# A change to a kernel

A Trainium2 kernel in raw Bass. Each change is traced through the code before it is run; then its result is given, and at the end why.

## The inputs

From the reference program:

~~~python
kernel_name = 'mk_hybrid_d1_jaxref_r8_6f90a3'
~~~

The reference program's inputs, by name, type and shape:

~~~text
L0_attn_a_x: float32 [4, 1024, 128]
L0_attn_a_w_attn: float32 [256, 128]
L0_attn_a_b_attn: float32 [256]
L0_attn_a_w_k2: float32 [128, 128]
L0_attn_a_b_k2: float32 [128]
L0_attn_a_w_proj: float32 [128, 128]
L0_attn_a_b_proj: float32 [128]
L0_attn_b_W_in: float32 [128, 512]
L0_attn_b_conv_w: float32 [256, 1, 4]
L0_attn_b_conv_b: float32 [256]
L0_attn_b_W_x: float32 [256, 96]
L0_attn_b_W_dt: float32 [64, 256]
L0_attn_b_b_dt: float32 [256]
L0_attn_b_A_log: float32 [256, 16]
L0_attn_b_D: float32 [256]
L0_attn_b_W_out: float32 [256, 128]
L0_ffn_sw1: float32 [128, 256]
L0_ffn_sw2: float32 [128, 256]
L0_ffn_sw3: float32 [256, 128]
L0_ffn_ew1: float32 [8, 128, 256]
L0_ffn_ew2: float32 [8, 128, 256]
L0_ffn_ew3: float32 [8, 256, 128]
L0_ffn_rw: float32 [128, 8]
L0_ffn_rb: float32 [8]
~~~

## The kernel

This version passes the check below. Parts that the changes do not touch are left out, as marked.

~~~python
from contextlib import ExitStack
import concourse.bass as bass
from concourse import mybir
ALU = mybir.AluOpType
ACT = mybir.ActivationFunctionType
AX = mybir.AxisListType
F32 = mybir.dt.float32
BF16 = mybir.dt.bfloat16
I32 = mybir.dt.int32
P = 128
B, T, D = 4, 1024, 128
N = B * T
HEADS, HD = 16, 8
GH = 4
GPB = HEADS // GH
GROUPS = B * GPB
BLK = T // P
PARTS = 3
COMBOS = PARTS * PARTS
KROWS = COMBOS * HD
# ... lines 21 to 24 left out
UNIT = 512
UPT = UNIT // P
ds = bass.ds
class Mem:
    def __init__(self, nc, ctx, stage):
        self.nc, self.ctx, self.stage, self.sems = nc, ctx, stage, []
    def sb(self, name, shape, dt=F32):
        return self.ctx.enter_context(self.nc.sbuf_tensor(f"{self.stage}_{name}", shape, dt))
    def ps(self, name, shape, dt=F32):
        return self.ctx.enter_context(self.nc.psum_tensor(f"{self.stage}_{name}", shape, dt))
    def sem(self, name):
        self.sems.append(self.ctx.enter_context(self.nc.semaphore(f"{self.stage}_{name}")))
        return self.sems[-1]
# ... lines 38 to 43 left out
    def pair(self, name):
        return [self.sem(f"{name}{k}") for k in range(2)]
class Turns:
    def __init__(self, eng, name, strides, room=4, first=0):
        self.eng = eng
        self.kept = {s: eng.alloc_register(f"{name}_turn_x{s}") for s in strides}
        self.scratch = [eng.alloc_register(f"{name}_value{n}") for n in range(room)]
        self.held = {}
        for s, r in self.kept.items():
            eng.reg_mov(r, s * first)
    def step(self):
        self.held = {}
        for s, r in self.kept.items():
            self.eng.reg_add(r, r, s)
    def at(self, stride, c):
        if c == 0:
            return self.kept[stride]
        if (stride, c) in self.held:
            return self.held[stride, c]
        if len(self.held) == len(self.scratch):
            r = self.held.pop(next(iter(self.held)))
        else:
            r = self.scratch[len(self.held)]
        self.held[stride, c] = r
        self.eng.reg_add(r, self.kept[stride], c)
        return r
class Linear:
    def __init__(self, turns, i, a=1, b=0):
        self.turns, self.i, self.a, self.b = turns, i, a, b
    def __mul__(self, n):
        return Linear(self.turns, self.i, self.a * n, self.b * n)
    def __add__(self, n):
        return Linear(self.turns, self.i, self.a, self.b + n)
    def __sub__(self, n):
        return self + -n
def now(v):
    return v.turns.at(v.a, v.b) if isinstance(v, Linear) else v
def constants(nc, m, dram):
    c = {}
    c["ident"] = m.sb("ident", [P, P])
# ... lines 84 to 86 left out
    c["strict"] = m.sb("strict", [P, GH, P])
    c["same_head"] = m.sb("same_head", [P, P])
    zrow = m.sb("zrow", [1, D])
    filled, made, zero_stored = m.sem("filled"), m.sem("made"), m.sem("zero_stored")
    with nc.Block() as block:
        @block.gpsimd
        def _(pool):
# ... lines 94 to 108 left out
            for d in range(HD):
                nc.gpsimd.affine_select(out=heads, in_=heads, compare_op=ALU.not_equal, fill=1.0, base=-GH * d,
                                        pattern=[[-GH * HD, GPB], [-1, GH], [0, HD]], channel_multiplier=1).then_inc(made, 1)
                pool.wait_ge(made, 6 + d)
        @block.sync
        def _(sp):
            sp.wait_ge(filled, 7)
            sp.dma_start(dram["xn"][N:N + 1, :], zrow[:]).then_inc(zero_stored, 16)
            sp.wait_ge(zero_stored, 16)
    return c
def project(nc, dram, c, a):
    with ExitStack() as ctx:
        m = Mem(nc, ctx, "proj")
        wrow = m.sb("wrow", [P, 3, P])
        wT = m.sb("wT", [P, 3, P])
        brow = m.sb("brow", [1, 3, P])
# ... lines 125 to 127 left out
        x = [m.sb(f"x{k}", [P, UPT, D]) for k in range(2)]
        stats = m.sb("stats", [P, UPT, 6])
        mv = [m.sb(f"mv{k}", [P, UPT, 2]) for k in range(2)]
        veps = m.sb("veps", [P, UPT])
        power = m.sb("power", [P, UPT])
        rstd = [m.sb(f"rstd{k}", [P, UPT]) for k in range(2)]
        xn = [m.sb(f"xn{k}", [P, UPT, D]) for k in range(2)]
# ... lines 135 to 142 stand in the diff
        w_loaded, w_turned, w_ready = m.sem("w_loaded"), m.sem("w_turned"), m.sem("w_ready")
        bias_ready, ones_ready = m.sem("bias_ready"), m.sem("ones_ready")
        veps_ready, passed = m.pair("veps"), m.sem("passed")
        x_loaded, stat, mean, rstd_ready, xn_ready = (m.pair(n) for n in ("x_loaded", "stat", "mean", "rstd", "xn_ready"))
        vp_ready, xT_made, xT_ready, mm_done = (m.pair(n) for n in ("vp_ready", "xT_made", "xT_ready", "mm_done"))
        q_ready, k_ready, ka_ready, qa_ready = (m.pair(n) for n in ("q_ready", "k_ready", "ka_ready", "qa_ready"))
        part1, rest1, part2, part3 = (m.pair(n) for n in ("part1", "rest1", "part2", "part3"))
        xn_stored, vp_stored, f_stored, parts_stored = (m.pair(n) for n in ("xn_st", "vp_st", "f_st", "parts_st"))
        def unit_of(t, i, k):
            at = ds(i * T + k * UNIT, UNIT) if not isinstance(i, int) else slice(i * T + k * UNIT, i * T + (k + 1) * UNIT)
# ... lines 153 to 155 left out
        with nc.Block() as block:
            @block.sync
            def _(sp):
                sp.dma_start(wrow[:, 0:2, :], a["w_attn"].rearrange("(j p) d -> p j d", p=P)).then_inc(w_loaded, 16)
                sp.dma_start(wrow[:, 2, :], a["w_k2"]).then_inc(w_loaded, 16)
                sp.dma_start(brow[:, 0:2, :], a["b_attn"].rearrange("(o j p) -> o j p", o=1, p=P)).then_inc(w_loaded, 16)
                sp.dma_start(brow[:, 2, :], a["b_k2"].rearrange("(o p) -> o p", o=1)).then_inc(w_loaded, 16)
                for k in range(2):
                    sp.dma_start(x[k][:], a["x"][k * UNIT:(k + 1) * UNIT, :].rearrange("(j p) d -> p j d", p=P)).then_inc(x_loaded[k], 16)
                def stores(i, k, more):
                    sp.wait_ge(xn_ready[k], i * UPT + UPT)
                    sp.dma_start(unit_of(dram["xn"], i, k), xn[k][:]).then_inc(xn_stored[k], 16)
                    if more:
                        sp.dma_start(x[k][:], unit_of(a["x"], i + 1, k)).then_inc(x_loaded[k], 16)
                    sp.wait_ge(vp_ready[k], i + 1)
                    sp.dma_start(unit_of(dram["vp"], i, k), vp[k][:].rearrange("p j h d -> p j (h d)")).then_inc(vp_stored[k], 16)
                def store_parts(i, k):
                    for s in range(PARTS):
                        sp.wait_ge((part1, part2, part3)[s][k], i + 1)
# ... lines 175 to 190 left out
            def _(dve):
                dve.wait_ge(w_loaded, 64)
                for j in range(3):
                    nc.vector.tensor_copy(bperm[:, j, :].rearrange("p (g d h) -> p g d h", g=GPB, h=GH),
                                          brow[:, j, :].rearrange("p (g h d) -> p g d h", g=GPB, h=GH)).then_inc(w_ready, 1)
                dve.wait_ge(w_turned, 1)
                nc.vector.tensor_copy(bias[:], psw[:, 3 * P:3 * P + 3]).then_inc(w_ready, 1)
                for j in range(3):
                    nc.vector.tensor_copy(wT[:, j, :].rearrange("p (g d h) -> p g d h", g=GPB, h=GH),
                                          psw[:, j * P:(j + 1) * P].rearrange("p (g h d) -> p g d h", g=GPB, h=GH)).then_inc(w_ready, 1)
                dve.wait_ge(w_ready, 7)
                nc.vector.tensor_scalar(sbias[:, 1:2], bias[:, 1:2], 1.0, None, ALU.mult).then_inc(bias_ready, 1)
                nc.vector.tensor_scalar(sbias[:, 0:1], bias[:, 0:1], SCALE, None, ALU.mult).then_inc(bias_ready, 1)
                nc.vector.tensor_scalar(sbias[:, 2:3], bias[:, 2:3], SCALE * 0.02, None, ALU.mult).then_inc(bias_ready, 1)
                def means(i, k):
                    dve.wait_ge(x_loaded[k], i * 16 + 16)
# ... lines 207 to 213 left out
                    dve.sem_inc(passed, 1)
                    for j in range(UPT):
                        nc.vector.bn_aggr(mv[k][:, j, :], stats[:, j, :]).then_inc(mean[k], 1)
                def normalise(i, k):
                    dve.wait_ge(rstd_ready[k], i + 1)
                    dve.wait_ge(xT_made[k], i)
                    dve.wait_ge(vp_ready[k], i)
                    dve.wait_ge(xn_stored[k], i * 16)
                    for j in range(UPT):
                        nc.vector.tensor_scalar(xn[k][:, j, :], x[k][:, j, :], mv[k][:, j, 0:1], rstd[k][:, j:j + 1],
                                                ALU.subtract, ALU.mult).then_inc(xn_ready[k], 1)
                def split_first(i, k):
# ... lines 226 to 239 stand in the diff
                with dve.Fori(0, B - 1) as i:
                    for k in range(2):
                        normalise(*ahead(i, k))
                        means(i + 1, k)
                        split_first(i, k)
                normalise(B - 1, 1)
                for k in range(2):
                    split_first(B - 1, k)
            @block.tensor
            def _(pe):
                pe.wait_ge(w_loaded, 64)
                for j in range(3):
                    turned = nc.tensor.transpose(psw[:, j * P:(j + 1) * P], wrow[:, j, :], c["ident"][:])
                pe.wait_ge(w_ready, 3)
                for j in range(3):
                    turned = nc.tensor.matmul(psw[:, 3 * P + j:3 * P + j + 1],
                                              bperm[:, j, :],
                                              c["ident"][0:1, 0:1], start=True, stop=True)
                turned.then_inc(w_turned, 1)
                pe.wait_ge(w_ready, 7)
                with pe.Fori(0, B) as i:
                    for k in range(2):
                        pe.wait_ge(xn_ready[k], i * UPT + UPT)
                        pe.wait_ge(xT_ready[k], i)
                        for j in range(UPT):
                            turned = nc.tensor.transpose(psx[k][:, j * P:(j + 1) * P], xn[k][:, j, :], c["ident"][:])
# ... lines 266 to 269 left out
                        pe.wait_ge(ka_ready[1 - k], i + k)
# ... lines 271 to 342 left out
STACKS = 4
RING = 4
SROWS = KROWS + PARTS
def rows_of(u):
    ch, j = UNITS[u]
    at = max(j * P, ch * QW)
# ... lines 349 to 360 left out
    for half in range(2):
# ... lines 362 to 368 left out
ROWT = row_tiles()
# ... lines 370 to 375 left out
def slot_costs():
# ... lines 377 to 380 left out
    for s, (u, heads) in enumerate(STEPS):
        half = len(heads) // 2 * rows_of(u)[1]
# ... lines 383 to 387 left out
    total, at, out = sum(cost[q] for q in slots), 0, {}
    for q in slots:
        at += cost[q]
        done = sum(len(v) for v in out.values())
# ... lines 392 to 412 left out
RPP = len(ORDER)
# ... lines 414 to 425 left out
def nth(g, x):
    if not isinstance(g, int):
        return g * RPP + (FIRST - 1 + x + 1)
    before = sum(kept(p, q) for p in range(g) for q in range(RPP))
# ... lines 430 to 435 left out
def attention(nc, dram, c):
    with ExitStack() as ctx:
        m = Mem(nc, ctx, "attn")
        qs = [m.sb(f"qs{k}", [SROWS, GH, T], BF16) for k in range(STACKS)]
        ks = [m.sb(f"ks{k}", [SROWS, GH, T], BF16) for k in range(STACKS)]
# ... lines 441 to 455 left out
        filled, passed, ones_ready, ones_stored = (m.sem(n) for n in ("filled", "passed", "ones_ready", "ones_st"))
        q_loaded, k_loaded = ([m.sem(f"{n}{k}") for k in range(STACKS)] for n in ("q_ld", "k_ld"))
        v_loaded, v_wide = m.pair("v_ld"), m.sem("v_wide")
# ... lines 459 to 464 left out
        split = [dram["parts"][q * PARTS:(q + 1) * PARTS].rearrange("s b (g d h) t -> (b g) s d (h t)", g=GPB, h=GH) for q in range(2)]
        yar = dram["yar"].rearrange("g (c j p) n -> g c p j n", c=2, p=P)
        def load_stack(sp, g, k):
            for s in range(PARTS):
                at = s * PARTS * HD
                sp.dma_start(ks[k][at:at + PARTS * HD], split[1][g]).then_inc(k_loaded[k], 16)
                sp.dma_start(qs[k][at:at + PARTS * HD],
                             split[0][g, s].unsqueeze(0).broadcast_to([PARTS, HD, GH * T])).then_inc(q_loaded[k], 16)
# ... lines 473 to 479 left out
        def row_tile(k, n, loads, bank, free):
# ... lines 481 to 485 left out
            blk, half, heads, w = ROWT[n]
# ... lines 487 to 507 left out
                done = nc.tensor.transpose(ps_rows[bank][:, b * P:(b + 1) * P], o[ch][:, b * P:(b + 1) * P], c["ident"][:])
# ... lines 509 to 540 left out
        def max_tile(g, n, bank, nth_done):
# ... lines 542 to 544 left out
            blk, half, heads, w = ROWT[n]
# ... lines 546 to 634 left out
        def widen(pool, g, k, loads):
            pool.wait_ge(v_loaded[k % 2], now(loads * 16))
            if not isinstance(g, int) or g >= 2:
                pool.wait_ge(pv_done, now((g - 1) * UPG))
            pool.sem_inc(passed, 1)
            nc.gpsimd.tensor_copy(vw[k % 2][:, :, :, 0:HD + 1].rearrange("p j h n -> p (j h) n"),
                                  vc[k % 2][:].rearrange("p j (h n) -> p (j h) n", h=GH)).then_inc(v_wide, 1)
# ... lines 642 to 664 left out
        with nc.Block() as block:
# ... lines 666 to 731 left out
            def _(act):
                act_group(act, 0, 0, False)
                turns = Turns(act, "attn_act", ATTN_STRIDES)
                with act.Fori(0, rounds) as turn:
                    i = Linear(turns, turn)
                    for k in range(4):
                        act_group(act, i * 4 + (k + 1), (k + 1) % 4, True)
                    turns.step()
# ... lines 740 to 743 left out
            def _(pool):
                for k in range(2):
                    nc.gpsimd.memset(vw[k][:], 0.0).then_inc(filled, 1)
                pool.wait_ge(filled, 2)
                widen(pool, 0, 0, 1)
                pool_group(pool, 0, 0, True, 1)
                turns = Turns(pool, "attn_pool", ATTN_STRIDES)
                with pool.Fori(0, rounds) as turn:
                    i = Linear(turns, turn)
                    for k in range(4):
                        pool_group(pool, i * 4 + (k + 1), (k + 1) % 4, True, i * 2 + ((k + 2) // 2 + 1))
                    turns.step()
                for g in range(GROUPS - 3, GROUPS):
# ... lines 757 to 964 stand in the diff
TILES_IN = N // P
SUB = 2
ROWS = SUB * P
TILES_EX = TOP * N // ROWS + EXPERTS
REGION = N + ROWS
EW = 2 * HIDDEN + HC * D
IDLE = EXPERTS * REGION
FULL = TOP * N // ROWS
ROWS_EX = IDLE + (TILES_EX - FULL) * ROWS
PADS = EXPERTS + TILES_EX - FULL
XROW = D + 2
TOKEN, GATE = D, D + 1
PADROW = TOP * N
# ... lines 978 to 981 left out
def unit_no(i, k):
    return slice(i * 2 + k, i * 2 + k + 1) if isinstance(i, int) else ds(i * 2 + k, 1)
def past(s, n):
    return not isinstance(s, int) or s >= n
def ffn(nc, dram, c, a, stage, src, dst):
    with ExitStack() as ctx:
# ... lines 988 to 993 left out
        w_loaded = m.sem("w_ld")
# ... lines 995 to 999 left out
def route(nc, dram, c, a, stage, src, w, w_loaded, count, t):
    with ExitStack() as ctx:
# ... lines 1002 to 1004 left out
        ones, before = m.sb("ones", [P, P], BF16), m.sb("before", [P, P], BF16)
# ... lines 1006 to 1009 left out
        xn = [m.sb(f"xn{k}", [P, TOP, UPT, XROW]) for k in range(2)]
# ... lines 1011 to 1031 left out
        s_loaded, ready, passed, counted = m.sem("s_ld"), m.sem("ready"), m.sem("passed"), m.sem("counted")
        x_loaded, xr_loaded, xT_made, stored = m.pair("x_ld"), m.pair("xr_ld"), m.sem("xT_made"), m.pair("stored")
# ... lines 1034 to 1124 left out
                done = nc.tensor.transpose(ps_x[:, j * P:(j + 1) * P], xn[k][:, 0, j, 0:D], c["ident"][:])
# ... lines 1126 to 1217 left out
                nc.vector.tensor_copy(before[:], c["strict"][:, 0, :]).then_inc(ready, 1)
# ... lines 1219 to 1337 left out
def make_table(nc, dve, t, count, step_dve, tabled):
    tiles, tilesi, ends, starts, onesv = t["tiles"], t["tilesi"], t["ends"], t["starts"], t["onesv"]
    tile, enum, begun, over, mine, rows, idle = (t[n] for n in ("tile", "enum", "begun", "over", "mine", "rows", "idle"))
    eid, first, at_expert, firsti = t["eid"], t["first"], t["at_expert"], t["firsti"]
# ... lines 1342 to 1367 left out
def run_experts(nc, dram, c, stage, w, w_loaded, t, base, base_loaded):
    with ExitStack() as ctx:
# ... lines 1370 to 1380 left out
        step, passed = m.sem("step"), m.sem("passed")
# ... lines 1382 to 1465 left out
                            done = nc.tensor.transpose(ps_x[q % 2][:, j * P:(j + 1) * P], x[q][:, j, 0:D], c["ident"][:])
# ... lines 1467 to 1515 left out
        y_loaded = [m.sem(f"y_ld{u}") for u in range(units)]
# ... lines 1517 to 1544 left out
def routing_scratch(nc, m, dram, stages):
    for name, shape, dt in (("ex", (ROWS_EX, XROW), F32), ("ey", (PADROW + PADS * ROWS, D), F32), ("base", (N, D), F32)):
        dram[name] = nc.dram_tensor(f"{name}_dram", shape, dt).ap()
# ... lines 1548 to 1551 left out
CH = INNER // P
# ... lines 1553 to 1559 left out
def scan(nc, dram, c, a, kept, dst):
    with ExitStack() as ctx:
        m = Mem(nc, ctx, "ssm")
        win, wconv = m.sb("win", [P, 2 * INNER]), m.sb("wconv", [P, TAPS, INNER])
        half = [m.sb(f"half{n}", [P, UPT, D]) for n in range(TOP)]
# ... lines 1565 to 1573 left out
        xn, xr = m.sb("xn", [P, UPT, D]), m.sb("xr", [P, UPT, D])
# ... lines 1575 to 1593 left out
        ps_y = [m.ps(f"ps_y{ch}", [P, UNIT]) for ch in range(CH)]
        w_loaded, w_ready, filled, passed, passed_sp, a_ready = (m.sem(n) for n in ("w_ld", "w_ready", "filled", "passed", "passed_sp", "a_ready"))
        x_loaded, stat, mean, veps_ready, rstd_ready, xn_ready = (m.pair(n) for n in ("x_ld", "stat", "mean", "veps", "rstd", "xn"))
# ... lines 1597 to 1602 left out
        dbx_done, scan_done, hc_done, y_done = (m.pair(n) for n in ("dbx", "scan", "hc", "y_done"))
# ... lines 1604 to 1615 left out
                done = nc.tensor.transpose(ps_m[:, j * P:(j + 1) * P], xn[:, j, :], c["ident"][:])
# ... lines 1617 to 1762 left out
                nc.tensor.matmul(ps_y[ch][:], c["ident"][:], hc[ch][r % 2][:], start=r == 0, stop=r == STATES - 1).then_inc(y_done[k], 1)
# ... lines 1764 to 1778 left out
        def core_dve(dve, i, k, n):
# ... lines 1780 to 1789 left out
            for ch in range(CH):
# ... lines 1791 to 1793 left out
                if k == 0:
                    state, start = h0[ch][:, n, :], 0.0
                else:
# ... lines 1797 to 1800 left out
                    state, start = h1[ch][:, n % 2, :], h0[ch][:, n, UNIT - 1:UNIT]
                nc.vector.tensor_tensor_scan(state, decay[ch][n % 2][:], ps_d[ch][:], start, ALU.mult, ALU.add).then_inc(scan_done[k], 1)
        def core_pool(pool, i, k, n):
            pool.wait_ge(c_kept[k], now(i * STATES + n + 1))
            for ch in range(CH):
# ... lines 1806 to 1810 left out
                state = h0[ch][:, n, :] if k == 0 else h1[ch][:, n % 2, :]
# ... lines 1812 to 1832 left out
        def add_x(dve, i, k):
            dve.wait_ge(o_done[k], now(i + 1))
            dve.wait_ge(xr_loaded[k], now(i * 16 + 16))
            dve.wait_ge(out_stored[1 - k], now((i + k) * 16))
            nc.vector.tensor_tensor(out[:].rearrange("p j d -> p (j d)"), ps_m[:], xr[:].rearrange("p j d -> p (j d)"), ALU.add).then_inc(out_ready[k], 1)
# ... lines 1838 to 1876 left out
        with nc.Block() as block:
# ... lines 1878 to 1978 left out
            def _(pool):
                nc.gpsimd.memset(power[:], -0.5).then_inc(filled, 1)
                nc.gpsimd.memset(pick[:], 0.0).then_inc(filled, 1)
                sum_pool(pool, 0, 0)
                pool.wait_ge(filled, 3)
                prepare_pool(pool, 0, 0, 1)
                for s in range(PARTS):
                    nc.gpsimd.affine_select(out=pick[:], in_=pick[:], compare_op=ALU.not_equal, fill=1.0, base=-BC * s,
                                            pattern=[[-1, BC], [0, P]], channel_multiplier=1).then_inc(filled, 1)
                    pool.wait_ge(filled, 4 + s)
                pool.sem_inc(filled, 1)
                pool_unit(pool, 0, 0, True)
                turns = Turns(pool, "ssm_pool", SCAN_STRIDES)
                with pool.Fori(0, last) as turn:
                    i = Linear(turns, turn)
                    pool_unit(pool, i, 1, True)
                    pool_unit(pool, i + 1, 0, True)
                    turns.step()
                pool_unit(pool, last, 1, False)
        m.clear()
def build(nc, x, w_attn, b_attn, w_k2, b_k2, w_proj, b_proj, W_in, conv_w, conv_b, W_x, W_dt, b_dt, A_log, D_skip, W_out,
          sw1, sw2, sw3, ew1, ew2, ew3, rw, rb, y):
    rows = x.rearrange("b t d -> (b t) d")
# ... lines 2002 to 2008 stand in the diff
    with ExitStack() as ctx:
        m = Mem(nc, ctx, "const")
        c = constants(nc, m, dram)
        routing_scratch(nc, m, dram, ("ffn1", "ffn2"))
        project(nc, dram, c, {"x": rows, "w_attn": w_attn, "b_attn": b_attn, "w_k2": w_k2, "b_k2": b_k2})
        attention(nc, dram, c)
        memory(nc, dram, c, {"x": rows, "w_proj": w_proj, "b_proj": b_proj})
        ffn(nc, dram, c, experts, "ffn1", dram["x1"], None)
        scan(nc, dram, c, {"W_in": W_in, "conv_w": conv_w, "conv_b": conv_b, "W_x": W_x, "W_dt": W_dt, "b_dt": b_dt,
                           "A_log": A_log, "D": D_skip, "W_out": W_out}, x2, x3)
# ... lines 2019 to 2041 left out
~~~

## The check

Each version is built for the chip and then run in the instruction-level simulator with its race detector on. The run must end, and the outputs must be finite and agree with the reference within bounds. A version can fail by a data race, a semaphore race, a deadlock, NaN or inf, wrong values, a read of memory that it has not written, or a refusal by the build. The simulator fills memory that was never written with NaN and refuses most reads of bytes that still belong to an earlier tile.

## Change 1, to the kernel above

~~~diff
--- before.py
+++ after.py
@@ -135,8 +135,8 @@
         vp = [m.sb(f"vp{k}", [P, UPT, HEADS, HD + 1]) for k in range(2)]
         xnT = [m.sb(f"xnT{k}", [P, UNIT]) for k in range(2)]
         f = [m.sb(f"f{k}", [P, 4, UNIT]) for k in range(2)]
-        r = [m.sb(f"r{k}", [P, 4, UNIT]) for k in range(2)]
-        parts = [m.sb(f"parts{k}", [P, 4, PARTS, UNIT], BF16) for k in range(2)]
+        r = [m.sb(f"r{k}", [P, 2, UNIT]) for k in range(2)]
+        parts = [m.sb(f"parts{k}", [P, 2, PARTS, UNIT], BF16) for k in range(2)]
         psw = m.ps("psw", [P, UNIT])
         psx = [m.ps(f"psx{k}", [P, UNIT]) for k in range(2)]
         psq = [m.ps(f"psq{j}", [P, UNIT]) for j in range(3)]
@@ -226,14 +226,12 @@
                     dve.wait_ge(q_ready[k], i + 1)
                     nc.vector.scalar_tensor_tensor(f[k][:, 2, :], f[k][:, 0, :], 0.02, f[k][:, 0, :],
                                                    ALU.mult, ALU.min).then_inc(qa_ready[k], 1)
-                    dve.wait_ge(qa_ready[k], i + 1)
                     dve.wait_ge(k_ready[k], i + 1)
-                    dve.wait_ge(ka_ready[k], i + 1)
                     dve.wait_ge(parts_stored[k], i * 16)
-                    nc.vector.tensor_copy(parts[k][:, :, 0, :], f[k][:]).then_inc(part1[k], 1)
+                    nc.vector.tensor_copy(parts[k][:, :, 0, :], f[k][:, 0:2, :]).then_inc(part1[k], 1)
                     dve.wait_ge(part1[k], i + 1)
                     dve.wait_ge(part3[k], i)
-                    nc.vector.tensor_tensor(r[k][:], f[k][:], parts[k][:, :, 0, :], ALU.subtract).then_inc(rest1[k], 1)
+                    nc.vector.tensor_tensor(r[k][:], f[k][:, 0:2, :], parts[k][:, :, 0, :], ALU.subtract).then_inc(rest1[k], 1)
                 for k in range(2):
                     means(0, k)
                 normalise(0, 0)
@@ -757,208 +755,241 @@
                     pool_group(pool, g, g % 4, g + 1 < GROUPS, (g + 1) // 2 + 1)
         m.clear()
 HALF = BLK // 2
-MEM_STRIDES = sorted({1, 2, 7, 8, 16, 32, 64, 2 * PARTS * 16, 2 * PARTS * 16})
+RTILES = 4
+AM_RING = 2
+BLOCKS = B * BLK
+HALVES = B * 2
 def memory(nc, dram, c, a):
     with ExitStack() as ctx:
         m = Mem(nc, ctx, "mem")
-        wrow, wT, wpad = m.sb("wrow", [P, P]), m.sb("wT", [P, P]), m.sb("wpad", [P, GPB, P])
+        wrow, wT = m.sb("wrow", [P, P]), m.sb("wT", [P, P])
         brow, bias2 = m.sb("brow", [P, P]), m.sb("bias2", [P, P])
-        qs = [m.sb(f"qs{k}", [KROWS, GH, T], BF16) for k in range(2)]
-        ks = [m.sb(f"ks{k}", [KROWS, GH, T], BF16) for k in range(2)]
-        yt, vs, e = m.sb("yt", [P, BLK, D]), m.sb("vs", [P, BLK, D]), m.sb("e", [P, BLK, D])
-        kaT, qaT, ka = m.sb("kaT", [P, T]), m.sb("qaT", [P, T]), m.sb("ka", [P, BLK, P])
-        yT = m.sb("yT", [P, T])
-        x, xb, x1 = m.sb("x", [P, BLK, D]), m.sb("xb", [P, BLK, D]), m.sb("x1", [P, BLK, D])
-        state = m.sb("state", [P, BLK, HEADS, 32])
-        am = [m.sb(f"am{s}", [P, GH, P]) for s in range(2)]
-        ymT = m.sb("ymT", [P, GPB, T])
-        ps_t, ps_state, ps_p = m.ps("ps_t", [P, T]), m.ps("ps_state", [P, P]), m.ps("ps_p", [P, HALF, P])
-        ps_a = [m.ps(f"ps_a{s}", [P, GH, P]) for s in range(2)]
-        ps_y = [m.ps(f"ps_y{s}", [P, HALF, P]) for s in range(2)]
-        w_loaded, w_turned, w_ready, w_spread, filled = (m.sem(n) for n in ("w_ld", "w_turned", "w_ready", "w_spread", "filled"))
-        bias_ready = m.sem("bias_ready")
-        y_loaded, v_loaded, ka_loaded, qa_loaded, x_loaded = (m.sem(n) for n in ("y_ld", "v_ld", "ka_ld", "qa_ld", "x_ld"))
-        qs_loaded, ks_loaded = m.pair("qs_ld"), m.pair("ks_ld")
-        e_ready, ka_turned, ka_ready, y_turned, yT_ready = (m.sem(n) for n in ("e_ready", "ka_turned", "ka_ready", "y_turned", "yT_ready"))
-        state_done, state_ready = m.sem("state_done"), m.sem("state_ready")
-        a_done, a_ready, y_done, ym_ready = (m.sem(n) for n in ("a_done", "a_ready", "y_done", "ym_ready"))
-        p_done, xb_ready, x1_ready, x1_stored, passed = (m.sem(n) for n in ("p_done", "xb_ready", "x1_ready", "x1_st", "passed"))
-        split = [dram["parts"][q * PARTS:(q + 1) * PARTS].rearrange("s b (g d h) t -> (b g) s d (h t)", g=GPB, h=GH) for q in (2, 3)]
+        qr = [m.sb(f"qr{k}", [P, GH, T]) for k in range(2)]
+        kr = [m.sb(f"kr{k}", [P, GH, T]) for k in range(2)]
+        kaT, qaT = ([m.sb(f"{n}{k}", [P, T]) for k in range(2)] for n in ("kaT", "qaT"))
+        yt, vs, e = ([m.sb(f"{n}{k}", [P, BLK, D]) for k in range(2)] for n in ("yt", "vs", "e"))
+        ew = [m.sb(f"ew{k}", [P, BLK, HEADS, 32]) for k in range(2)]
+        ka = [m.sb(f"ka{k}", [P, HALF, P]) for k in range(3)]
+        x, xb = ([m.sb(f"{n}{k}", [P, BLK, D]) for k in range(2)] for n in ("x", "xb"))
+        x1 = [m.sb(f"x1{k}", [P, HALF, D]) for k in range(2)]
+        state = [m.sb(f"state{k}", [P, P]) for k in range(2)]
+        am = [m.sb(f"am{s}", [P, RTILES, GPB, P]) for s in range(AM_RING)]
+        ysT = [m.sb(f"ysT{k}", [P, HALF, P]) for k in range(2)]
+        ps_a = [m.ps(f"ps_a{r}", [P, GPB, P]) for r in range(RTILES)]
+        ps_y = [m.ps(f"ps_y{k}", [P, HALF, P]) for k in range(2)]
+        ps_p = m.ps("ps_p", [P, HALF, P])
+        ps_s = m.ps("ps_s", [P, UNIT])
+        w_loaded, w_turned, w_ready, bias_ready = (m.sem(n) for n in ("w_ld", "w_turned", "w_ready", "bias_ready"))
+        r_loaded, y_loaded, v_loaded, ka_loaded, qa_loaded, x_loaded = (m.pair(n) for n in ("r_ld", "y_ld", "v_ld", "ka_ld", "qa_ld", "x_ld"))
+        blank, e_ready, ew_ready, ka_turned, ka_ready = (m.sem(n) for n in ("blank", "e_ready", "ew_ready", "ka_turned", "ka_ready"))
+        state_done, state_ready, a_done, a_ready, y_done = (m.sem(n) for n in ("state_done", "state_ready", "a_done", "a_ready", "y_done"))
+        ys_ready, p_done, xb_ready, x1_ready, x1_stored, passed, passed_sp = (m.sem(n) for n in ("ys_ready", "p_done", "xb_ready", "x1_ready", "x1_st", "passed", "passed_sp"))
+        feature = [dram["fT"][q].rearrange("(g d r) (b t) -> b r d g t", g=GPB, d=HD, b=B) for q in range(2)]
         yar = dram["yar"].rearrange("(b g) (j p) n -> b g p j n", b=B, p=P)
-        def load_stack(sp, i, hg):
-            k = hg % 2
-            sp.wait_ge(a_done, i * 32 + (hg - 1) * 8 if hg >= 2 else i * 32)
-            for s in range(PARTS):
-                at = s * PARTS * HD
-                sp.dma_start(qs[k][at:at + PARTS * HD],
-                             split[0][i * GPB + hg, s].unsqueeze(0).broadcast_to([PARTS, HD, GH * T])).then_inc(qs_loaded[k], 16)
-                sp.dma_start(ks[k][at:at + PARTS * HD], split[1][i * GPB + hg]).then_inc(ks_loaded[k], 16)
-        def products(i, hg, b):
-            t, k = hg * BLK + b, hg % 2
+        def load_batch(sp, i):
+            k = i % 2
+            if i >= 2:
+                sp.wait_ge(a_done, (i - 1) * BLK)
+            for r in range(RTILES):
+                sp.dma_start(kr[k][32 * r:32 * r + HD], feature[1][i, r]).then_inc(r_loaded[k], 16)
+                sp.dma_start(qr[k][32 * r:32 * r + HD], feature[0][i, r]).then_inc(r_loaded[k], 16)
+            if i >= 2:
+                sp.wait_ge(ka_turned, (i - 1) * 2)
+            sp.dma_start(kaT[k][:], dram["fT"][1, :, i * T:(i + 1) * T]).then_inc(ka_loaded[k], 16)
+            if i >= 2:
+                sp.wait_ge(y_done, (i - 1) * BLK)
+                sp.wait_ge(e_ready, i - 1)
+                sp.sem_inc(passed_sp, 1)
+            for g in range(GPB):
+                sp.dma_start(yt[k][:, :, g * GH * HD:(g + 1) * GH * HD], yar[i, g]).then_inc(y_loaded[k], 16)
+            sp.dma_start(vs[k][:], dram["xn"][i * T + 1:(i + 1) * T + 1, :].rearrange("(j p) d -> p j d", p=P)).then_inc(v_loaded[k], 16)
+            sp.dma_start(qaT[k][:], dram["fT"][0, :, i * T:(i + 1) * T]).then_inc(qa_loaded[k], 16)
+            if i >= 2:
+                sp.wait_ge(xb_ready, i - 1)
+            sp.dma_start(x[k][:], a["x"][i * T:(i + 1) * T, :].rearrange("(j p) d -> p j d", p=P)).then_inc(x_loaded[k], 16)
+        def products(t):
+            i, b = t // BLK, t % BLK
+            k = i % 2
             if b == 0:
-                nc.tensor.wait_ge(qs_loaded[k], now(i * (2 * PARTS * 16) + (hg // 2 + 1) * PARTS * 16))
-                nc.tensor.wait_ge(ks_loaded[k], now(i * (2 * PARTS * 16) + (hg // 2 + 1) * PARTS * 16))
-            nc.tensor.wait_ge(a_ready, now(i * 32 + t - 1) if t else now(i * 32))
-            for h in range(GH):
-                done = nc.tensor.matmul(ps_a[t % 2][:, h, :], ks[k][:, h, b * P:(b + 1) * P], qs[k][:, h, b * P:(b + 1) * P],
-                                        start=True, stop=True)
+                nc.tensor.wait_ge(r_loaded[k], (i // 2 + 1) * 2 * RTILES * 16)
+            nc.tensor.wait_ge(a_ready, t * RTILES)
+            for g in range(GPB):
+                for r in range(RTILES):
+                    at = slice(32 * r, 32 * r + HD)
+                    done = nc.tensor.matmul(ps_a[r][:, g, :], kr[k][at, g, b * P:(b + 1) * P], qr[k][at, g, b * P:(b + 1) * P],
+                                            start=True, stop=True)
             done.then_inc(a_done, 1)
-        def outputs(i, hg, b):
-            t, half = hg * BLK + b, b // HALF
-            out = ps_y[half][:, b % HALF, :]
-            if b % HALF == 0:
-                if hg:
-                    nc.tensor.wait_ge(ym_ready, now(i * 8 + hg * 2 - 1 + half))
-                else:
-                    nc.tensor.wait_ge(ym_ready, now(i * 8))
-            if hg == 0 and b:
-                nc.tensor.wait_ge(state_ready, now(i * 7 + b))
-            nc.tensor.matmul(out, state[:, b, hg * GH:(hg + 1) * GH, :].rearrange("p h n -> p (h n)"), qaT[:, b * P:(b + 1) * P],
-                             start=True, stop=False)
-            nc.tensor.wait_ge(a_ready, now(i * 32 + t + 1))
-            for h in range(GH):
-                at = (hg * GH + h) * HD
-                done = nc.tensor.matmul(out[32 * h:32 * h + HD], e[:, b, at:at + HD], am[t % 2][:, h, :], start=False, stop=True)
+        def outputs(t):
+            i, b, half = t // BLK, t % BLK, t // HALF
+            k = i % 2
+            out = ps_y[half % 2][:, b % HALF, :]
+            if b == 0:
+                nc.tensor.wait_ge(y_loaded[k], (i // 2 + 1) * GPB * 16)
+                nc.tensor.wait_ge(qa_loaded[k], (i // 2 + 1) * 16)
+            if b % HALF == 0 and half >= 2:
+                nc.tensor.wait_ge(ys_ready, half - 1)
+            nc.tensor.matmul(out, yt[k][:, b, :], c["ident"][:], start=True, stop=False, skip_group_check=True)
+            if b:
+                nc.tensor.wait_ge(state_ready, i * (BLK - 1) + b)
+                nc.tensor.matmul(out, state[b % 2][:], qaT[k][:, b * P:(b + 1) * P], start=False, stop=False, skip_group_check=True)
+            else:
+                nc.tensor.wait_ge(ew_ready, (i + 1) * GH)
+            for r in range(RTILES):
+                nc.tensor.wait_ge(a_ready, t * RTILES + r + 1)
+                for g in range(GPB):
+                    done = nc.tensor.matmul(out[32 * g:32 * g + 32], ew[k][:, b, g * GH + r, :], am[t % AM_RING][:, r, g, :],
+                                            start=False, stop=r == RTILES - 1, skip_group_check=True)
             done.then_inc(y_done, 1)
-        def add_state(i, b):
+        def turn_ka(half):
+            if half % 2 == 0:
+                nc.tensor.wait_ge(ka_loaded[half // 2 % 2], (half // 4 + 1) * 16)
+            if half:
+                nc.tensor.wait_ge(ka_ready, half)
+            else:
+                nc.tensor.wait_ge(w_ready, 1)
+            if half >= 2:
+                nc.tensor.wait_ge(x1_ready, half - 1)
+            for b in range(HALF):
+                at = (half % 2 * HALF + b) * P
+                done = nc.tensor.transpose(ps_p[:, b, :], kaT[half // 2 % 2][:, at:at + P], c["ident"][:])
+            done.then_inc(ka_turned, 1)
+        def add_state(t):
+            i, b = t // BLK, t % BLK
+            nc.tensor.wait_ge(ka_ready, t // HALF + 1)
             if b == 0:
-                nc.tensor.wait_ge(e_ready, now(i * 1 + 1))
-                nc.tensor.wait_ge(ka_ready, now(i * 1 + 1))
-            nc.tensor.wait_ge(state_ready, now(i * 7 + b))
-            nc.tensor.matmul(ps_state[:], ka[:, b, :], e[:, b, :], start=b == 0, stop=True,
-                             skip_group_check=b > 0).then_inc(state_done, 1)
+                nc.tensor.wait_ge(e_ready, i + 1)
+            nc.tensor.wait_ge(state_ready, i * (BLK - 1) + b)
+            nc.tensor.matmul(ps_s[:, 0:P], ka[t // HALF % 3][:, b % HALF, :], e[i % 2][:, b, :], start=b == 0, stop=True,
+                             skip_group_check=True).then_inc(state_done, 1)
+        def project_half(half):
+            nc.tensor.wait_ge(ys_ready, half + 1)
+            nc.tensor.wait_ge(ka_ready, min(half + 2, HALVES))
+            nc.tensor.wait_ge(x1_ready, half)
+            for b in range(HALF):
+                done = nc.tensor.matmul(ps_p[:, b, :], ysT[half % 2][:, b, :], wT[:], start=True, stop=True)
+            done.then_inc(p_done, 1)
+        def make_e(dve, i):
+            k, n = i % 2, i // 2
+            dve.wait_ge(v_loaded[k], n * 16 + 16)
+            dve.wait_ge(y_loaded[k], (n + 1) * GPB * 16)
+            if i >= 2:
+                dve.wait_ge(state_done, (i - 1) * (BLK - 1))
+                dve.wait_ge(ew_ready, (i - 1) * GH)
+            nc.vector.tensor_tensor(e[k][:], vs[k][:], yt[k][:], ALU.subtract).then_inc(e_ready, 1)
+        def mask_products(dve, t):
+            dve.wait_ge(a_done, t + 1)
+            if t >= AM_RING:
+                dve.wait_ge(y_done, t - AM_RING + 1)
+            for r in range(RTILES):
+                nc.vector.tensor_tensor(am[t % AM_RING][:, r], ps_a[r][:], c["strict"][:], ALU.mult).then_inc(a_ready, 1)
+        def mask_state(dve, t):
+            i, b = t // BLK, t % BLK
+            dve.wait_ge(state_done, i * (BLK - 1) + b + 1)
+            if t:
+                dve.wait_ge(y_done, t)
+            nc.vector.tensor_tensor(state[(b + 1) % 2][:], ps_s[:, 0:P], c["same_head"][:], ALU.mult).then_inc(state_ready, 1)
+        def add_x(dve, half):
+            i = half // 2
+            dve.wait_ge(p_done, half + 1)
+            dve.wait_ge(xb_ready, i + 1)
+            if half >= 2:
+                dve.wait_ge(x1_stored, (half - 1) * 16)
+            at = half % 2 * HALF
+            nc.vector.tensor_tensor(x1[half % 2][:], ps_p[:], xb[i % 2][:, at:at + HALF, :], ALU.add).then_inc(x1_ready, 1)
         with nc.Block() as block:
             @block.sync
             def _(sp):
                 sp.dma_start(wrow[:], a["w_proj"]).then_inc(w_loaded, 16)
                 sp.dma_start(brow[:], a["b_proj"].rearrange("(o n) -> o n", o=1).broadcast_to([P, P])).then_inc(w_loaded, 16)
-                with sp.Fori(0, B) as i:
-                    sp.wait_ge(ka_turned, i)
-                    sp.dma_start(kaT[:], dram["fT"][1, :, ds(i * T, T)]).then_inc(ka_loaded, 16)
-                    sp.wait_ge(e_ready, i)
-                    sp.sem_inc(passed, 1)
-                    sp.dma_start(vs[:], dram["xn"][ds(i * T + 1, T), :].rearrange("(j p) d -> p j d", p=P)).then_inc(v_loaded, 16)
-                    sp.wait_ge(y_turned, i)
-                    for g in range(GPB):
-                        sp.dma_start(yt[:, :, g * GH * HD:(g + 1) * GH * HD], yar[i, g]).then_inc(y_loaded, 16)
-                    sp.wait_ge(y_done, i * 32)
-                    sp.sem_inc(passed, 1)
-                    sp.dma_start(qaT[:], dram["fT"][0, :, ds(i * T, T)]).then_inc(qa_loaded, 16)
-                    load_stack(sp, i, 0)
-                    load_stack(sp, i, 1)
-                    sp.wait_ge(xb_ready, i)
-                    sp.dma_start(x[:], a["x"][ds(i * T, T), :].rearrange("(j p) d -> p j d", p=P)).then_inc(x_loaded, 16)
-                    load_stack(sp, i, 2)
-                    load_stack(sp, i, 3)
+                for i in range(B):
+                    load_batch(sp, i)
             @block.tensor
             def _(pe):
                 pe.wait_ge(w_loaded, 32)
-                nc.tensor.transpose(ps_t[:, 0:P], wrow[:], c["ident"][:]).then_inc(w_turned, 1)
-                pe.wait_ge(w_ready, 1)
-                pe.wait_ge(filled, 2)
-                turns = Turns(pe, "mem_pe", MEM_STRIDES)
-                with pe.Fori(0, B) as turn:
-                    i = Linear(turns, turn)
-                    pe.wait_ge(ka_loaded, now(i * 16 + 16))
-                    pe.wait_ge(yT_ready, now(i * 1))
-                    for b in range(BLK):
-                        done = nc.tensor.transpose(ps_t[:, b * P:(b + 1) * P], kaT[:, b * P:(b + 1) * P], c["ident"][:])
-                    done.then_inc(ka_turned, 1)
-                    pe.wait_ge(qa_loaded, now(i * 16 + 16))
-                    for t in range(GPB * BLK):
-                        products(i, t // BLK, t % BLK)
-                        if t < BLK - 1:
-                            add_state(i, t)
-                        if t == 0:
-                            pe.wait_ge(y_loaded, now(i * 64 + 64))
-                            for b in range(BLK):
-                                done = nc.tensor.transpose(ps_t[:, b * P:(b + 1) * P], yt[:, b, :], c["ident"][:])
-                            done.then_inc(y_turned, 1)
-                        if t:
-                            outputs(i, (t - 1) // BLK, (t - 1) % BLK)
-                    outputs(i, GPB - 1, BLK - 1)
-                    pe.wait_ge(yT_ready, now(i * 1 + 1))
-                    pe.wait_ge(w_spread, HEADS * 16)
-                    for half in range(2):
-                        pe.wait_ge(ym_ready, now(i * 8 + 7 + half))
-                        pe.wait_ge(x1_ready, now(i * 2 + half))
-                        for b in range(half * HALF, (half + 1) * HALF):
-                            out = ps_p[:, b % HALF, :]
-                            nc.tensor.matmul(out, yT[:, b * P:(b + 1) * P], wT[:], start=True, stop=False)
-                            for hg in range(GPB):
-                                done = nc.tensor.matmul(out, ymT[:, hg, b * P:(b + 1) * P], wpad[:, hg, :], start=False, stop=hg == GPB - 1)
-                        done.then_inc(p_done, 1)
-                    turns.step()
+                nc.tensor.transpose(ps_p[:, 0, :], wrow[:], c["ident"][:]).then_inc(w_turned, 1)
+                products(0)
+                turn_ka(0)
+                for t in range(BLOCKS):
+                    if t + 1 < BLOCKS:
+                        products(t + 1)
+                    outputs(t)
+                    if t % BLK < BLK - 1:
+                        add_state(t)
+                    if t % HALF == 1 and t // HALF + 1 < HALVES:
+                        turn_ka(t // HALF + 1)
+                    if t % HALF == 2 and t >= HALF:
+                        project_half(t // HALF - 1)
+                project_half(HALVES - 1)
             @block.vector
             def _(dve):
-                nc.vector.memset(wpad[:], 0.0).then_inc(filled, 1)
-                nc.vector.memset(state[:], 0.0).then_inc(filled, 1)
-                dve.wait_ge(w_turned, 1)
-                nc.vector.tensor_copy(wT[:], ps_t[:, 0:P]).then_inc(w_ready, 1)
-                dve.wait_ge(w_loaded, 32)
-                nc.vector.tensor_scalar(bias2[:], brow[:], 2.0, None, ALU.mult).then_inc(bias_ready, 1)
-                dve.wait_ge(filled, 2)
-                turns = Turns(dve, "mem_dve", MEM_STRIDES)
-                with dve.Fori(0, B) as turn:
-                    i = Linear(turns, turn)
-                    dve.wait_ge(v_loaded, now(i * 16 + 16))
-                    dve.wait_ge(y_loaded, now(i * 64 + 64))
-                    dve.wait_ge(y_done, now(i * 32))
-                    nc.vector.tensor_tensor(e[:], vs[:], yt[:], ALU.subtract).then_inc(e_ready, 1)
-                    for t in range(GPB * BLK):
-                        dve.wait_ge(a_done, now(i * 32 + t + 1))
-                        if t >= 2:
-                            dve.wait_ge(y_done, now(i * 32 + t - 1))
-                        nc.vector.tensor_tensor(am[t % 2][:], ps_a[t % 2][:], c["strict"][:], ALU.mult).then_inc(a_ready, 1)
-                        if t < BLK - 1:
-                            dve.wait_ge(state_done, now(i * 7 + t + 1))
-                            nc.vector.tensor_tensor(state[:, t + 1, :, 0:HD], ps_state[:].rearrange("p (h d) -> p h d", d=HD),
-                                                    c["same_head"][:].rearrange("p (h d) -> p h d", d=HD), ALU.mult).then_inc(state_ready, 1)
-                    for half in range(2):
-                        dve.wait_ge(p_done, now(i * 2 + half + 1))
-                        dve.wait_ge(xb_ready, now(i * 1 + 1))
-                        dve.wait_ge(x1_stored, now(i * 32 + half * 16))
-                        nc.vector.tensor_tensor(x1[:, half * HALF:(half + 1) * HALF, :], ps_p[:], xb[:, half * HALF:(half + 1) * HALF, :],
-                                                ALU.add).then_inc(x1_ready, 1)
-                    turns.step()
+                mask_products(dve, 0)
+                make_e(dve, 0)
+                for t in range(BLOCKS):
+                    if t + 1 < BLOCKS:
+                        mask_products(dve, t + 1)
+                    if t % BLK < BLK - 1:
+                        mask_state(dve, t)
+                    if t % HALF == 2 and t >= HALF:
+                        add_x(dve, t // HALF - 1)
+                    if t % BLK == 3 and t // BLK + 1 < B:
+                        make_e(dve, t // BLK + 1)
+                add_x(dve, HALVES - 1)
             @block.scalar
             def _(act):
-                def batch(i, turn):
-                    act.wait_ge(ka_turned, now(i * 1 + 1))
-                    act.wait_ge(state_done, now(i * 7))
-                    nc.scalar.activation(ka[:].rearrange("p j n -> p (j n)"), ps_t[:], ACT.Copy).then_inc(ka_ready, 1)
-                    act.wait_ge(y_turned, now(i * 1 + 1))
-                    act.wait_ge(p_done, now(i * 2))
-                    nc.scalar.activation(yT[:], ps_t[:], ACT.Copy).then_inc(yT_ready, 1)
-                    if isinstance(i, int):
-                        act.wait_ge(w_ready, 1)
-                        act.wait_ge(filled, 2)
-                        for h in range(HEADS):
-                            at = 32 * (h % GH)
-                            act.dma_start(wpad[at:at + HD, h // GH, :], wT[h * HD:(h + 1) * HD, :]).then_inc(w_spread, 16)
-                    for hg in range(GPB):
-                        for half in range(2):
-                            act.wait_ge(y_done, now(i * 32 + (hg * BLK + (half + 1) * HALF)))
-                            nc.scalar.activation(ymT[:, hg, half * HALF * P:(half + 1) * HALF * P],
-                                                 ps_y[half][:].rearrange("p j n -> p (j n)"), ACT.Copy).then_inc(ym_ready, 1)
-                    for half in range(2):
-                        at = turn * T + half * HALF * P
-                        act.wait_ge(x1_ready, now(i * 2 + (half + 1)))
-                        act.dma_start(dram["x1"][slice(at, at + HALF * P) if isinstance(at, int) else ds(at, HALF * P), :].rearrange("(j p) d -> p j d", p=P),
-                                      x1[:, half * HALF:(half + 1) * HALF, :]).then_inc(x1_stored, 16)
-                batch(0, 0)
-                turns = Turns(act, "mem_act", MEM_STRIDES, first=1)
-                with act.Fori(1, B) as turn:
-                    batch(Linear(turns, turn), turn)
-                    turns.step()
-                act.wait_ge(x1_stored, B * 32)
+                def keep_ka(half):
+                    act.wait_ge(ka_turned, half + 1)
+                    if half >= 3:
+                        before = half - 2
+                        act.wait_ge(state_done, before // 2 * (BLK - 1) + (HALF if before % 2 else 0))
+                    nc.scalar.activation(ka[half % 3][:], ps_p[:], ACT.Copy).then_inc(ka_ready, 1)
+                def keep_y(half):
+                    act.wait_ge(y_done, (half + 1) * HALF)
+                    if half >= 2:
+                        act.wait_ge(p_done, half - 1)
+                    nc.scalar.activation(ysT[half % 2][:], ps_y[half % 2][:], ACT.Copy).then_inc(ys_ready, 1)
+                def store_x1(half):
+                    act.wait_ge(x1_ready, half + 1)
+                    act.dma_start(dram["x1"][half * HALF * P:(half + 1) * HALF * P, :].rearrange("(j p) d -> p j d", p=P),
+                                  x1[half % 2][:]).then_inc(x1_stored, 16)
+                act.wait_ge(w_turned, 1)
+                nc.scalar.activation(wT[:], ps_p[:, 0, :], ACT.Copy).then_inc(w_ready, 1)
+                keep_ka(0)
+                for half in range(HALVES):
+                    if half + 1 < HALVES:
+                        keep_ka(half + 1)
+                    if half >= 1:
+                        store_x1(half - 1)
+                    keep_y(half)
+                store_x1(HALVES - 1)
+                act.wait_ge(x1_stored, HALVES * 16)
             @block.gpsimd
             def _(pool):
+                def widen(i):
+                    k = i % 2
+                    pool.wait_ge(e_ready, i + 1)
+                    if i >= 2:
+                        pool.wait_ge(y_done, (i - 1) * BLK)
+                    pool.sem_inc(passed, 1)
+                    for r in range(GH):
+                        nc.gpsimd.tensor_copy(ew[k][:].rearrange("p j (g h) n -> p j g h n", h=GH)[:, :, :, r, r * HD:(r + 1) * HD],
+                                              e[k][:].rearrange("p j (g h d) -> p j g h d", g=GPB, h=GH)[:, :, :, r, :]).then_inc(ew_ready, 1)
+                def add_bias(i):
+                    pool.wait_ge(x_loaded[i % 2], i // 2 * 16 + 16)
+                    if i >= 2:
+                        pool.wait_ge(x1_ready, (i - 1) * 2)
+                    pool.sem_inc(passed, 1)
+                    nc.gpsimd.tensor_tensor(xb[i % 2][:], x[i % 2][:], bias2[:].unsqueeze(1).broadcast_to([P, BLK, P]), ALU.add).then_inc(xb_ready, 1)
+                for k in range(2):
+                    nc.gpsimd.memset(ew[k][:], 0.0).then_inc(blank, 1)
+                pool.wait_ge(blank, 2)
+                widen(0)
+                pool.wait_ge(w_loaded, 32)
+                nc.gpsimd.tensor_scalar(bias2[:], brow[:], 2.0, 1.0, ALU.mult, ALU.mult).then_inc(bias_ready, 1)
                 pool.wait_ge(bias_ready, 1)
-                with pool.Fori(0, B) as i:
-                    pool.wait_ge(x_loaded, i * 16 + 16)
-                    pool.wait_ge(x1_ready, i * 2)
-                    nc.gpsimd.tensor_tensor(xb[:], x[:], bias2[:].unsqueeze(1).broadcast_to([P, BLK, P]), ALU.add).then_inc(xb_ready, 1)
+                add_bias(0)
+                for i in range(1, B):
+                    widen(i)
+                    add_bias(i)
         m.clear()
 EXPERTS, HIDDEN, TOP = 8, 256, 2
 HC = HIDDEN // P
@@ -2002,7 +2033,7 @@
     def scratch(name, shape, dt=F32):
         return nc.dram_tensor(name, shape, dt).ap()
     dram = {"xn": scratch("xn_dram", (N + 1, D)), "vp": scratch("vp_dram", (N, HEADS * (HD + 1))),
-            "fT": scratch("fT_dram", (2, P, N)), "parts": scratch("parts_dram", (4 * PARTS, B, P, T), BF16),
+            "fT": scratch("fT_dram", (2, P, N)), "parts": scratch("parts_dram", (2 * PARTS, B, P, T), BF16),
             "yar": scratch("yar_dram", (16, T, 32)), "x1": scratch("x1_dram", (N, D))}
     x2, x3 = scratch("x2_dram", (N, D)), scratch("x3_dram", (N, D))
     experts = {"sw1": sw1, "sw2": sw2, "sw3": sw3, "ew1": ew1, "ew2": ew2, "ew3": ew3, "rw": rw, "rb": rb}
~~~

### Trace

1. The hunks, in order.
 - `project` buffers: `r` and `parts` shrink from 4 to 2 planes.
 - `split_first`: the copy and subtract read `f[k][:, 0:2, :]`; the DVE waits on `qa_ready` and `ka_ready` go.
 - `memory`: rewritten and fully unrolled. It has new tiles `qr`, `kr`, `ew`, `ka` (ring of 3), `state` (2), `am` (2), `ysT`; PSUM `ps_a0..3`, `ps_y0..1`, `ps_p`, `ps_s`; new semaphores on all five engines. `MEM_STRIDES` goes.
 - `build`: `parts` DRAM scratch goes from 12 to 6 planes.

2. Does dropping the `ka_ready` wait leave a reader or writer of `f` unordered? The copy and subtract now touch only planes 0 and 1, covered by `q_ready` and `k_ready`. Plane 3's producer is still waited for by PE at `pe.wait_ge(ka_ready[1 - k], i + k)`, which holds back the matmuls of the next unit. Later users of `qa_ready`, and the store that must fit the smaller `parts`, are in left-out lines, so nothing is concluded about them.

3. Do the remaining readers of `parts` fit 6 planes? `attention` slices `q * PARTS:(q + 1) * PARTS` for q in 0, 1, reaching plane 6. The old `memory` reader of q = 2, 3 is gone; the new one reads `fT`. In bounds.

4. Space. The new `memory` tiles per partition:
 - four weight and bias tiles 2048; `qr`+`kr` 65536; `kaT`+`qaT` 16384; `yt`, `vs`, `e` 24576;
 - `ew` 32768; `ka` 6144; `x`+`xb` 16384; `x1` 4096; `state` 1024; `am` 16384; `ysT` 4096.
 The sum is 189440 bytes, 185 KiB. Printed constants add about 3.5 KiB against roughly 208 KiB usable, leaving about 19 KiB for three unseen constant lines. PSUM: 4 + 2 + 1 + 1 = 8 banks, exactly full.

5. Are the small matmuls legal and free of bank conflicts? `products` uses K = 8 rows at partitions 0, 32, 64, 96, and row tile r writes only `ps_a[r]`, its own bank. The Trainium skill's PSUM page forbids different row tiles in one bank at the same time; separate banks satisfy that. In `outputs` each g writes `out[32 * g:32 * g + 32]`, a quadrant per column tile. Its first matmul has `start=True`, clearing bits of the whole bank, but earlier blocks of that bank have no further accumulation pending. The layout also agrees: row 32g + 8r + d matches the natural order (g h d).

6. The state chain. `add_state(t)` waits `state_ready` >= 7i + b before adding, and `mask_state(t)` waits `y_done` >= t before writing `state[(b + 1) % 2]`, last read by `outputs(t - 1)` or earlier. At t = 8 it writes `state[1]`, last read by t = 7; `y_done` 8 covers that. Ordered.

7. The `am` ring. `mask_products(t)` from t = 2 waits `y_done` >= t - 1, so `outputs(t - 2)` is done, and PE issues that before `products(t)`. `products(t + 1)` waits `a_ready` >= 4(t + 1), which DVE supplies from `mask_products(t)` one trip earlier. For t = 0..4 this advances.

8. The one-bank `ps_p` is shared by `turn_ka` and `project_half`. Do the waits agree with PE program order? HALF = BLK // 2 = 4, HALVES = 8.
 - Before the loop: `turn_ka(0)` waits `ka_loaded[0]` 16 and `w_ready` 1. ACT supplies `w_ready` after `w_turned`. It passes, and `keep_ka(0)` makes `ka_ready` 1.
 - t = 1: 1 % 4 == 1, so `turn_ka(1)`; it waits `ka_ready` 1, with no `x1_ready` wait since half < 2. `keep_ka(1)` makes `ka_ready` 2.
 - t = 2: 2 % 4 == 2, but `t >= HALF` is false, so no projection.
 - t = 3: `outputs(3)` makes `y_done` 4; ACT's `keep_y(0)` can follow only after `keep_ka(1)`, already met.
 - t = 5: 5 % 4 == 1, so `turn_ka(5 // 4 + 1)` = `turn_ka(2)`.

9. `turn_ka(2)` waits `ka_loaded[1]` >= 16 (batch 1 is loaded without waits), `ka_ready` >= 2 (met), and `if half >= 2: nc.tensor.wait_ge(x1_ready, half - 1)`, i.e. `x1_ready` >= 1. Who raises `x1_ready`? Only `add_x`, whose first call `add_x(dve, 0)` begins with `dve.wait_ge(p_done, half + 1)`, i.e. `p_done` >= 1. Only `project_half` raises `p_done`. Its first call on PE is under `if t % HALF == 2 and t >= HALF`, at t = 6, giving `project_half(0)`. That comes after `turn_ka(2)` in the PE stream.

10. Could another path supply `x1_ready`? At t = 5 DVE has passed `mask_products(6)` and `mask_state(5)`. At t = 6 it waits in `mask_products(dve, 7)` for `a_done` 8, from `products(7)`, which PE issues at the start of its t = 6 trip, also behind the blocked wait. ACT, in trip half = 1, stands in `keep_ka(2)` on `ka_turned` 3. SP waits in `load_batch(2)` for `a_done` 8. Pool, after `add_bias(0)`, reaches `widen(1)` and needs `e_ready` 2, which DVE makes only at t = 3; that happens, but Pool raises neither `x1_ready` nor `p_done`, and stops later at `widen(2)`. No engine can release PE. `project_half(0)`'s own wait `ka_ready` >= 2 fits a projection issued before `turn_ka(2)`, so waits and issue order disagree by one trip.

11. Does anything fail sooner on the way? `ew` is zeroed and `blank` 2 awaited before `widen(0)`; `outputs(0)` waits `ew_ready` 4. `kr` and `qr` are read only in the loaded 8 rows per tile, after `r_loaded[0]` 128 = 8 DMAs × 16. `ka[0]`, `ka[1]` are guarded by `ka_ready`. `bias2` is read after `bias_ready`. No unordered access appears before t = 5.

12. The cycle is certain on every schedule: PE waits for `x1_ready` 1, DVE needs `p_done` 1, and PE alone would raise it after that wait. The unseen store in `project` is the only earlier unknown. The forecast is a hang in `memory` at PE's t = 5.

Verdict before the run: it deadlocks (chance of passing: 3 in 100).

### Result

The version deadlocked.

~~~text
DeadlockException: Deadlock detected!
simulate(): machine quiescent with 41 timeline(s) still parked — deadlock:
  core 0 I-5523: parked on SemWait { wait: SyncWait { sync_type: semaphore, id: 228, ant_name: Some("mem_a_done"), wait_mode: sem_ge_imm, wait_value: Some(8), wait_reg: None }, receive_overhead_ns: 0 }
  core 0 I-5862: parked on SemWait { wait: SyncWait { sync_type: semaphore, id: 234, ant_name: Some("mem_x1_ready"), wait_mode: sem_ge_imm, wait_value: Some(1), wait_reg: None }, receive_overhead_ns: 29 }
  core 0 I-7124: parked on SemWait { wait: SyncWait { sync_type: semaphore, id: 228, ant_name: Some("mem_a_done"), wait_mode: sem_ge_imm, wait_value: Some(8), wait_reg: None }, receive_overhead_ns: 11 }
[cut]
~~~

## Trying a fix

Step 9 found it: I-5862, on `mem_x1_ready` 1, is PE in `turn_ka(2)`. I-5523 and I-7124, on `mem_a_done` 8, match SP and DVE in step 10. The text is cut. Separately, `x1_stored` at `(half - 1) * 16` can be filled by the next store's unordered increments.

~~~diff
--- before.py
+++ after.py
@@ -894,5 +894,5 @@
             dve.wait_ge(xb_ready, i + 1)
             if half >= 2:
-                dve.wait_ge(x1_stored, (half - 1) * 16)
+                dve.wait_ge(x1_stored, half * 16)
             at = half % 2 * HALF
             nc.vector.tensor_tensor(x1[half % 2][:], ps_p[:], xb[i % 2][:, at:at + HALF, :], ALU.add).then_inc(x1_ready, 1)
@@ -916,5 +916,5 @@
                     if t % BLK < BLK - 1:
                         add_state(t)
-                    if t % HALF == 1 and t // HALF + 1 < HALVES:
+                    if t % HALF == 3 and t // HALF + 1 < HALVES:
                         turn_ka(t // HALF + 1)
                     if t % HALF == 2 and t >= HALF:
~~~

`project_half(0)` now runs at t = 6 and `turn_ka(2)` at t = 7, so `x1_ready` 1 can arrive; later halves repeat this order, and `ka_ready` still arrives for `add_state` one trip later. `add_x` now counts every store issued before it, and ACT issues `store_x1(half - 1)` without needing `add_x(half)`. No space is added. The remaining risk is a second fault after t = 5, or in values the hang never let the check compare. Chance of passing: 85 in 100.

The patched version passed the check.

The run confirms the deadlock is gone, in the check and not on a chip. Moving `turn_ka` after `project_half` cures it. The `x1_stored` hunk was not tested alone, so no run shows its need. It rests on the code: `store_x1(half - 1)` can be issued before the old wait of `add_x(half)` passes, and its increments are ordered neither after that wait nor after the increments that the wait counts. It gives up an overlap: `add_x(half)` now waits for the other buffer's store too, where a semaphore per buffer would not. The forecast's "counts every store issued before it" holds only under `if half >= 2:`; `add_x(1)` waits for no store.

## Why change 1 failed

The rule comes from the code: an engine's stream goes in order, so a wait cannot be met by something behind it. Before the change `ps_t` took the transposes and `ps_p` only the projection, so no transpose had a wait on `x1_ready`. A chip would hang too: the Trainium skill's page on hangs lists unsatisfiable semaphore waits as a usual cause (not run).

The trace in hindsight. The forecast was right. Steps 8 to 10 decided it, with the right cause, and step 10 placed both `a_done` 8 waits before the message. One slip, in step 12: "The unseen store in `project` is the only earlier unknown". Step 2 had also left later users of `qa_ready` open, and step 4 three unseen constant lines. The first result settles those for the build and simulator up to the park, and the patched version's pass settles the rest for the check. The trace did not weigh that two stores in flight share `x1_stored`.

To carry over. When helpers on one engine take turns on a shared buffer, or a call is moved within an engine's stream, list that engine's issue order and check that every wait's count can be reached without anything that stands behind the wait on that engine.
